# A change to a kernel

A Trainium2 kernel in raw Bass. Each change is traced through the code before it is run; then its result is given, and at the end why.

## The inputs

The reference program's inputs, by name, type and shape:

~~~text
x: float32 [2, 1024, 256]
cond_1024: float32 [2, 256]
L0_attn_Wq: float32 [256, 256]
L0_attn_Wk: float32 [256, 256]
L0_attn_Wv: float32 [256, 256]
L0_attn_conv_q: float32 [256, 4]
L0_attn_conv_k: float32 [256, 4]
L0_attn_conv_v: float32 [256, 4]
L0_attn_Wb: float32 [256, 4]
L0_attn_fir_s: float32 [256, 3]
L0_attn_fir_m: float32 [256, 15]
L0_attn_fir_l: float32 [256, 64]
L0_attn_gW1: float32 [5376, 512]
L0_attn_gb1: float32 [512]
L0_attn_gW2: float32 [512, 20]
L0_attn_gb2: float32 [20]
L0_attn_log_tau: float32 [4]
L0_attn_eps_logit: float32 [4, 5]
L0_attn_norm_w: float32 [64]
L0_attn_Wo: float32 [256, 256]
L0_cond2_W: float32 [256, 512]
L0_cond2_b: float32 [256]
L0_cond2_alpha: float32 [256]
L0_ffn_gate_w: float32 [8, 256]
L0_ffn_gate_b: float32 [8]
L0_ffn_w1: float32 [8, 1024, 256]
L0_ffn_b1: float32 [8, 1024]
L0_ffn_w2: float32 [8, 256, 1024]
L0_ffn_b2: float32 [8, 256]
~~~

## The kernel

This version passes the check below. Parts that the changes do not touch are left out, as marked.

~~~python
from collections import namedtuple
from contextlib import ExitStack
import numpy as np
import concourse.bass as bass
from concourse import mybir
F32 = mybir.dt.float32
ALU = mybir.AluOpType
ACT = mybir.ActivationFunctionType
AX = mybir.AxisListType
P = 128
B, T, D = 2, 1024, 256
C = D // P
J = C * B
H, DV = 4, 64
NP = 5
NS = 4
SUB = 4
# ... lines 18 to 22 left out
CH = 64
CHUNKS = T // CH
HF = 512
E, EH = 8, 1024
N = 512
SEG = 128
BLOCKS = B * T // P + E - 1
# ... lines 30 to 32 left out
def load_and_spike(nc, d, m):
    PARTS = 2
    TU = T // PARTS
    SU = TU * SUB
    UNITS = PARTS * J
    RING = J
    HALF = float(1.5 * 2 ** 23)
    I16 = mybir.dt.int16
    with ExitStack() as own:
        sb = lambda n, s, t=F32: own.enter_context(nc.sbuf_tensor("spike_" + n, s, t))
        sem = lambda n: m.early.enter_context(nc.semaphore("spike_" + n))
# ... lines 44 to 48 left out
        line = [sb(f"line{i}", [P, SUB, TU]) for i in range(2)]
# ... lines 50 to 64 left out
        CHUNKS = W_TILES // W_CHUNK
# ... lines 66 to 74 left out
        w_in = [sem(f"gate_w_in{i}") for i in range(2)]
# ... lines 76 to 257 left out
def project(nc, d, m):
    with ExitStack() as own:
        sb = lambda n, s: own.enter_context(nc.sbuf_tensor("proj_" + n, s, F32))
        sem = lambda n: m.whole.enter_context(nc.semaphore("proj_" + n))
# ... lines 262 to 281 left out
        UNITS = [(i, j) for i in range(3) for j in range(J)]
# ... lines 283 to 285 left out
        TILES = T // P
# ... lines 287 to 337 left out
        def _(act):
# ... lines 339 to 360 left out
            for e in range(2):
                for half in range(2):
                    to = m.beta[e * DV:(e + 1) * DV].rearrange("p (i h) (c b) -> p i h c b", h=2, b=B)
# ... lines 364 to 392 left out
def fir(nc, d, m):
    TILES = B * T // P
# ... lines 395 to 397 left out
    STEP = PER * G
    STEPS = D // STEP
    RING = 3
    S_TAPS = FIR[0]
    with ExitStack() as own:
        sb = lambda n, s: own.enter_context(nc.sbuf_tensor("fir_" + n, s, F32))
        sem = lambda n: m.whole.enter_context(nc.semaphore("fir_" + n))
# ... lines 405 to 408 left out
        v_bank, y_bank, z_bank, s_bank = (
            [own.enter_context(nc.psum_tensor(f"fir_{n}_bank{i}", [P, N], F32)) for i in range(2)] for n in "vyzs")
# ... lines 411 to 418 left out
        LONG_AT = (2, 1)
# ... lines 420 to 444 left out
        def _(pe):
            for i in range(V_BANKS):
                if i >= 2:
                    pe.wait_ge(vt_ready, i - 1)
                for w in range(2 * i, 2 * i + 2):
                    b, t0 = w // CHUNKS, w % CHUNKS * CH
# ... lines 451 to 466 left out
            def turned(n):
# ... lines 468 to 474 left out
            def short_turned(i):
# ... lines 476 to 478 left out
                for a in range(2 * i, 2 * i + 2):
                    b, t0 = divmod(a * P, T)
# ... lines 481 to 510 left out
        def _(dve):
# ... lines 512 to 524 left out
            for n in range(STEPS):
                dve.wait_ge(z_psum, n + 1)
                for f in range(2):
                    for half in range(2):
                        to = m.path[half * CH:(half + 1) * CH, :, LONG_AT[f], n * STEP:(n + 1) * STEP]
# ... lines 530 to 533 left out
def attend(nc, d, m):
    HALF = CHUNKS // 2
    CJ = HALF * J
    BLK = CH // 2
    PER = N // CH
    with ExitStack() as own:
        sb = lambda n, s: own.enter_context(nc.sbuf_tensor("delta_" + n, s, F32))
        sem = lambda n: m.whole.enter_context(nc.semaphore("delta_" + n))
# ... lines 542 to 546 left out
        top = sb("top", [P, CJ, BLK])
# ... lines 548 to 551 left out
        bank = lambda n: own.enter_context(nc.psum_tensor("delta_" + n, [P, N], F32))
# ... lines 553 to 575 left out
        def _(pe):
# ... lines 577 to 639 left out
            def change(n):
# ... lines 641 to 683 left out
        def _(act):
# ... lines 685 to 712 left out
            for n in range(CHUNKS):
# ... lines 714 to 724 left out
                for e in range(2):
                    to = m.path[hd(half), :, NP - 2, :].rearrange("p (b i) (c e v) -> p i e c b v", b=B, c=C, e=2)[:, i, e]
# ... lines 727 to 733 left out
        def _(dve):
            dve.wait_ge(upto_in, 16)
            GROW = 2 * (BLK - 1)
            def fetch(h):
                dve.wait_ge(raw_ready, RAWS * (h + 1))
                if h:
                    dve.wait_ge(inv_scaled, 1)
                for e in range(2):
                    for x in range(2):
                        nc.vector.transpose(below[blk(e, x)].rearrange("p i q -> p i q"),
                                            raw[h][blk(e, x), :, x * BLK:(x + 1) * BLK].rearrange("p n i -> p i n")
                                            ).then_inc(moved, 1)
                nc.vector.transpose(beta[:], m.beta[:, h * HALF:(h + 1) * HALF, :].rearrange("p n j -> p (n j)")
                                    ).then_inc(moved, 1)
                if h:
                    dve.wait_ge(tt_ready, 4)
                    dve.wait_ge(top_ready, 2)
                nc.vector.memset(inv[:], 0.0).then_inc(set_, 1)
                dve.wait_ge(set_, 2 * h + 1)
                nc.vector.memset(inv[:].rearrange("p i c -> p (i c)")[:, ::BLK + 1], 1.0).then_inc(set_, 1)
                dve.wait_ge(moved, 5 * (h + 1))
                nc.vector.tensor_tensor(below[:], below[:], beta[:].unsqueeze(2).broadcast_to([P, BLK, BLK]),
                                        ALU.mult).then_inc(scaled, 1)
                dve.wait_ge(scaled, h + 1)
                dve.wait_ge(set_, 2 * h + 2)
# ... lines 759 to 781 left out
            def local(n):
                dve.wait_ge(l_psum, n + 1)
                nc.vector.tensor_tensor(loc[n % 2][:], l_bank, upto[:].unsqueeze(1).broadcast_to([P, J, CH]),
                                        ALU.mult).then_inc(loc_ready, 1)
# ... lines 786 to 801 left out
def mix(nc, d, m):
    TILES = N // P
    CHUNKS = B * T // N
    PH = NP * H
    with ExitStack() as own:
        sb = lambda n, s: own.enter_context(nc.sbuf_tensor("mix_" + n, s, F32))
        sem = lambda n: m.whole.enter_context(nc.semaphore("mix_" + n))
# ... lines 809 to 816 left out
        b2 = sb("gb2r", [P, PH])
# ... lines 818 to 823 left out
        top = sb("top", [P, TILES * H])
# ... lines 825 to 831 left out
        hid_bank = [own.enter_context(nc.psum_tensor(f"hid_bank{i}", [P, N], F32)) for i in range(2)]
# ... lines 833 to 837 left out
        s = namedtuple("MixSemaphores", names)(*(sem("m_" + n) for n in names))
# ... lines 839 to 843 left out
        def _(sp):
            sp.dma_start(w1h[:], d.gW1[0:D, :].rearrange("(c p) n -> p c n", p=P)).then_inc(s.g_in, 16)
            sp.dma_start(w2[:], d.gW2.rearrange("(f p) n -> p f n", p=P)).then_inc(s.g_in, 16)
            sp.dma_start(wo[:], d.Wo.rearrange("(c p) n -> p c n", p=P)).then_inc(s.g_in, 16)
            for h in range(P // DV):
                sp.dma_start(nw[h * DV:(h + 1) * DV, :], d.norm_w.unsqueeze(1)).then_inc(s.g_in, 16)
            sp.dma_start(b2[:], d.gb2.partition_broadcast(P)).then_inc(s.g_in, 16)
            sp.dma_start(raw[:, 0, 0:H], d.log_tau.partition_broadcast(P)).then_inc(s.g_in, 16)
            sp.dma_start(raw[:, 1, :], d.eps_logit.rearrange("h p -> (h p)").partition_broadcast(P)).then_inc(s.g_in, 16)
            for c in range(C):
                sp.dma_start(m.xT[:, c * B:(c + 1) * B, :], d.xT[c * P:(c + 1) * P]).then_inc(s.x_in, 16)
            sp.wait_ge(s.w1s_scaled, 1)
            sp.dma_start(m.w1s[31:32, :], d.gb1.unsqueeze(0)).then_inc(s.gb1_in, 16)
        @block.gpsimd
        def _(pool):
# ... lines 859 to 863 left out
            def weigh(a):
# ... lines 865 to 868 left out
                nc.gpsimd.tensor_tensor(x, x, w, ALU.mult).then_inc(s.weighted, 1)
# ... lines 870 to 872 left out
        def _(act):
# ... lines 874 to 883 left out
            def gelu(n):
                act.wait_ge(s.st_psum, n + 1)
                nc.scalar.copy(st_t[:], st_bank[:]).then_inc(s.st_ready, 1)
                for f in range(HF // P):
                    act.wait_ge(s.hid_psum, 4 * n + f + 1)
                    nc.scalar.activation(gel[:, f, :], hid_bank[f % 2][:], ACT.Gelu).then_inc(s.gelu_ready, 1)
# ... lines 890 to 899 left out
            def turned_back(a):
                act.wait_ge(s.ot_psum, a + 1)
                k = a % TILES
                nc.scalar.copy(o_t[:, :, k * P:(k + 1) * P],
                               hid_bank[k % 2][:, 0:D].rearrange("p (c t) -> p c t", c=C)).then_inc(s.ot_ready, 1)
# ... lines 905 to 920 left out
        def _(pe):
            def hidden(n):
                b, t0 = where(n)
                pe.wait_ge(s.norm_ready, n + 1)
                pe.wait_ge(s.plain_sums, TILES * (n + 1))
                for k in range(TILES):
                    last = nc.tensor.transpose(st_bank[:, k * P:(k + 1) * P], st[n % 2][:, k, :], m.eye[:])
                last.then_inc(s.st_psum, 1)
                for f in range(HF // P):
                    if n or f >= 2:
                        pe.wait_ge(s.gelu_ready, 4 * n + f - 1)
                    for c in range(C):
                        nc.tensor.matmul(hid_bank[f % 2][:], w1h[:, c, f * P:(f + 1) * P],
                                         m.hs[:, c * B + b, t0:t0 + N], start=(c == 0), stop=False)
                    pe.wait_ge(s.st_ready, n + 1)
                    nc.tensor.matmul(hid_bank[f % 2][:], m.w1s[:, f * P:(f + 1) * P], st_t[:],
                                     start=False, stop=True).then_inc(s.hid_psum, 1)
            def logits(n):
# ... lines 939 to 943 left out
                last.then_inc(s.lg_psum, 1)
# ... lines 945 to 974 left out
        def _(dve):
            dve.wait_ge(s.g_in, LOADS * 16)
            nc.vector.tensor_scalar(m.w1s[0:96, :], m.w1s[0:96, :], 1.0 / DV, None, ALU.mult).then_inc(s.w1s_scaled, 1)
            nc.vector.tensor_scalar(wo[:].rearrange("p c n -> p (c n)"), wo[:].rearrange("p c n -> p (c n)"),
                                    nw[:], None, ALU.mult).then_inc(s.w1s_scaled, 1)
            nc.vector.tensor_scalar(tmp[:, 1, 0:H], raw[:, 0, 0:H], -1.0, None, ALU.mult).then_inc(s.small, 1)
# ... lines 981 to 991 left out
            nc.vector.tensor_copy(by_head(itau[:]), tmp[:, 0, 0:H].unsqueeze(2).broadcast_to([P, H, NP])).then_inc(s.small, 1)
            dve.wait_ge(s.soft_exp, 3)
            nc.vector.tensor_scalar(eps[:], tmp[:, 3, :], 0.2, None, ALU.mult).then_inc(s.small, 1)
            dve.wait_ge(s.small, 7)
            nc.vector.tensor_reduce(tmp[:, 1, 0:H], by_head(eps[:]), AX.X, ALU.add).then_inc(s.small, 1)
            dve.wait_ge(s.small, 8)
            nc.vector.tensor_scalar(tmp[:, 2, 0:H], tmp[:, 1, 0:H], -1.0, 1.0, ALU.mult, ALU.add).then_inc(s.small, 1)
            dve.wait_ge(s.small, 9)
            nc.vector.tensor_copy(by_head(keep[:]), tmp[:, 2, 0:H].unsqueeze(2).broadcast_to([P, H, NP])).then_inc(s.small, 1)
            dve.wait_ge(s.small, 10)
            dve.wait_ge(s.st_set, 4)
            dve.wait_ge(s.x_in, C * 16)
# ... lines 1004 to 1014 left out
            def scores(n):
# ... lines 1016 to 1018 left out
                dve.wait_ge(s.lg_psum, n + 1)
                nc.vector.tensor_tensor(rows(lg), st_bank[:, 0:TILES * PH].rearrange("p (t n) -> p t n", t=TILES),
                                        each(b2), ALU.add).then_inc(s.soft, 1)
                dve.wait_ge(s.soft, SOFT * n + 1)
                nc.vector.tensor_tensor(rows(lg), rows(lg), each(itau), ALU.mult).then_inc(s.soft, 1)
                dve.wait_ge(s.soft, SOFT * n + 2)
                nc.vector.tensor_reduce(top[:], flat, AX.X, ALU.max).then_inc(s.soft, 1)
                dve.wait_ge(s.soft, SOFT * n + 3)
                nc.vector.tensor_tensor(flat, flat, top[:].unsqueeze(2).broadcast_to([P, TILES * H, NP]),
                                        ALU.subtract).then_inc(s.shifted, 1)
            def probs(n):
# ... lines 1030 to 1033 left out
                nc.vector.tensor_reduce(top[:], flat(lg), AX.X, ALU.add).then_inc(s.soft, 1)
                dve.wait_ge(s.soft, SOFT * n + 4)
                nc.vector.reciprocal(top[:], top[:]).then_inc(s.soft, 1)
                dve.wait_ge(s.soft, SOFT * n + 5)
                nc.vector.tensor_tensor(flat(lg), flat(lg), top[:].unsqueeze(2).broadcast_to([P, TILES * H, NP]),
                                        ALU.mult).then_inc(s.soft, 1)
                dve.wait_ge(s.soft, SOFT * n + 6)
                nc.vector.tensor_tensor(rows(lg), rows(lg), each(keep), ALU.mult).then_inc(s.shifted, 1)
# ... lines 1042 to 1050 left out
            def squares(n):
                dve.wait_ge(s.mixed, TILES * (n + 1))
                nc.vector.tensor_tensor(o2[:], o[:], o[:], ALU.mult).then_inc(s.squared, 1)
# ... lines 1054 to 1056 left out
            def normed(n):
# ... lines 1058 to 1061 left out
                nc.vector.tensor_tensor(x, x, rs[:].unsqueeze(2).broadcast_to([P, TILES * H, DV]),
                                        ALU.mult).then_inc(s.on_ready, 1)
            def residual(n):
                b, t0 = where(n)
# ... lines 1066 to 1084 left out
def recur(nc, d, m):
    SWEEPS, TOL = 8, 4e-6
    HALVES = T // N
    UNITS = B * HALVES * C
    ALL = SWEEPS * UNITS
    with ExitStack() as own:
        sb = lambda n, s: own.enter_context(nc.sbuf_tensor("recur_" + n, s, F32))
        sem = lambda n: m.whole.enter_context(nc.semaphore("recur_" + n))
        wg = sb("wg", [P, 2 * C, D])
# ... lines 1094 to 1099 left out
        other = sb("h_other", [P, J, 1 + T])
        step = sb("step", [P, UNITS, N])
        rest = sb("rest", [P, UNITS, N])
        change = sb("change", [P, UNITS, N])
        worst = sb("worst", [P, UNITS])
        fine = sb("fine", [P, UNITS])
# ... lines 1106 to 1115 stand in the diff
        state = (m.h, other)
        RING = 4
        a_bank = bank[:RING]
        j_bank = bank[RING:]
        LAG_F, LAG_R, LAG_SCAN, LAG_ADD = 1, 1, 2, 3
        def unit(u):
            bn, c = divmod(u % UNITS, C)
            b, n = divmod(bn, HALVES)
            return b, n * N, c
        def before(u):
            b, t0, c = unit(u)
            return state[u // UNITS % 2][:, c * B + b, t0:t0 + N]
        def at(u):
            b, t0, c = unit(u)
            return state[u // UNITS % 2][:, c * B + b, 1 + t0:1 + t0 + N]
        def after(u):
            b, t0, c = unit(u)
            return state[(u // UNITS + 1) % 2][:, c * B + b, 1 + t0:1 + t0 + N]
        block = own.enter_context(nc.Block())
        @block.sync
        def _(sp):
            sp.dma_start(wg[:], d.wgT.rearrange("(k p) n -> p k n", p=P)).then_inc(s.w_in, 16)
# ... lines 1138 to 1161 stand in the diff
                if u >= RING:
                    pe.wait_ge(s.f_ready, u - RING + 1)
                nc.tensor.matmul(out, m.eye[:], zw[:, c * B + b, t0:t0 + N], start=True, stop=False)
                pe.wait_ge(s.h_ready, u - u % C + C)
                for k in range(C):
                    last = nc.tensor.matmul(out, wg[:, k, c * P:(c + 1) * P],
                                            state[u // UNITS % 2][:, k * B + b, t0:t0 + N], start=False,
                                            stop=(k == C - 1))
                last.then_inc(s.a_psum, 1)
            pe.wait_ge(s.fine_ready, 1)
            nc.tensor.matmul(bank[0][:, 0:UNITS], m.ones[:], fine[:], start=True, stop=True).then_inc(s.fine_psum, 1)
            pe.wait_ge(s.verdict, 3)
            apart = pe.value_load(found_int[0:1, 0:1], min_val=0, max_val=1)
            with pe.If(apart > 0):
                with pe.Fori(0, T) as t:
                    pe.wait_ge(s.seq_h, t + 1)
                    for c in range(C):
                        for k in range(C):
                            last = nc.tensor.matmul(bank[0][:, c * B:(c + 1) * B], wg[:, k, c * P:(c + 1) * P],
                                                    m.h[:, k * B:(k + 1) * B, bass.ds(t, 1)].rearrange("p b o -> p (b o)"),
# ... lines 1182 to 1185 left out
        def _(act):
            act.wait_ge(s.w_in, W_IN)
            for u in range(UNITS):
                b, t0, c = unit(u)
                j = c * B + b
                nc.scalar.activation(m.h[:, j, 1 + t0:1 + t0 + N], m.xT[:, j, t0:t0 + N], ACT.Tanh,
                                     scale=0.5).then_inc(s.h_ready, 1)
            for u in range(UNITS):
                b, t0, c = unit(u)
# ... lines 1195 to 1201 stand in the diff
                nc.scalar.activation(a_bank[u % RING][:], a_bank[u % RING][:], ACT.Sigmoid).then_inc(s.g_ready, 1)
            def value(u):
                act.wait_ge(s.u_ready, u + 1)
                nc.scalar.activation(step[:, u % UNITS, :], a_bank[u % RING][:], ACT.Tanh).then_inc(s.f_ready, 1)
            def slope(u):
                c = u % C
# ... lines 1208 to 1211 left out
                nc.scalar.activation(out, step[:, u % UNITS, :], ACT.Square).then_inc(s.sq_ready, 1)
# ... lines 1213 to 1222 left out
            apart = act.value_load(found_int[0:1, 0:1], min_val=0, max_val=1)
            with act.If(apart > 0):
                with act.Fori(0, T) as t:
# ... lines 1226 to 1228 left out
                    nc.scalar.activation(m.h[:, :, bass.ds(t + 1, 1)].rearrange("p j o -> p (j o)"), one[:, 2, :],
# ... lines 1230 to 1232 left out
        def _(pool):
            pool.wait_ge(s.h_ready, UNITS)
            def residual(u):
                pool.wait_ge(s.f_ready, u + 1)
                nc.gpsimd.tensor_tensor(rest[:, u % UNITS, :], step[:, u % UNITS, :], at(u),
                                        ALU.subtract).then_inc(s.res_ready, 1)
            def move(u):
                pool.wait_ge(s.change_ready, u + 1)
                nc.gpsimd.tensor_tensor(after(u), at(u), change[:, u % UNITS, :], ALU.add).then_inc(s.h_ready, 1)
            for u in range(ALL + LAG_ADD):
                if LAG_R <= u < ALL + LAG_R:
                    residual(u - LAG_R)
                if u >= LAG_ADD:
# ... lines 1246 to 1262 stand in the diff
                dve.wait_ge(s.g_ready, u + 1)
                nc.vector.tensor_tensor(x, x, m.xT[:, c * B + b, t0:t0 + N], ALU.mult).then_inc(s.gz_ready, 1)
                dve.wait_ge(s.gz_ready, u + 1)
                nc.vector.scalar_tensor_tensor(x, before(u), leak[:, c:c + 1], x, ALU.mult, ALU.add).then_inc(s.u_ready, 1)
            def solve(u):
                b, t0, c = unit(u)
                r = u % UNITS
                first = 0.0 if t0 == 0 else change[:, r - C, N - 1:N]
                dve.wait_ge(s.j_ready, u + 1)
                dve.wait_ge(s.res_ready, u + 1)
                if t0:
                    dve.wait_ge(s.change_ready, u - C + 1)
                nc.vector.tensor_tensor_scan(change[:, r, :], j_bank[u % RING][:], rest[:, r, :], first,
                                             ALU.mult, ALU.add).then_inc(s.change_ready, 1)
# ... lines 1277 to 1288 left out
            nc.vector.tensor_reduce(found[:, 0:1], bank[0][:, 0:UNITS], AX.X, ALU.add).then_inc(s.verdict, 1)
# ... lines 1290 to 1294 left out
            dve.wait_ge(s.h_ready, UNITS + ALL)
            apart = dve.value_load(found_int[0:1, 0:1], min_val=0, max_val=1)
            with dve.If(apart > 0):
                nc.vector.tensor_copy(one[:, 0, :], m.h[:, :, 0]).then_inc(s.seq_h, 1)
                at_t = lambda x, t: x[:, :, bass.ds(t, 1)].rearrange("p j o -> p (j o)")
                with dve.Fori(0, T) as t:
                    dve.wait_ge(s.seq_h, t + 1)
                    nc.vector.tensor_tensor(one[:, 2, :], at_t(m.h, t), leak_j[:], ALU.mult).then_inc(s.seq_hl, 1)
                    dve.wait_ge(s.seq_psum, t + 1)
                    nc.vector.tensor_tensor(one[:, 0, :], bank[0][:, 0:J], at_t(zw, t), ALU.add).then_inc(s.seq_a, 1)
                    dve.wait_ge(s.seq_g, t + 1)
                    nc.vector.tensor_tensor(one[:, 1, :], one[:, 1, :], at_t(m.xT, t), ALU.mult).then_inc(s.seq_u, 1)
# ... lines 1307 to 1310 left out
def experts(nc, d, m, out):
    TOK = B * T
    TILES = TOK // P
    K2 = EH // P
    with ExitStack() as own:
        sb = lambda n, s: own.enter_context(nc.sbuf_tensor("moe_" + n, s, F32))
        sem = lambda n: m.whole.enter_context(nc.semaphore("moe_" + n))
        I32 = mybir.dt.int32
        w2 = sb("w2", [P, E, K2, D])
        b1 = sb("b1", [P, E, K2])
        b2 = sb("b2", [P, E, D])
        gw = sb("gw", [P, C, E])
        gb = sb("gb", [P, E])
        order = sb("order", [P, E])
# ... lines 1325 to 1330 stand in the diff
        total = sb("total", [P, TILES, E])
        cum = sb("cum", [P, TILES + 1, E])
        more = sb("more", [P, E, TILES])
        nblk = sb("nblk", [P, E])
# ... lines 1335 to 1363 stand in the diff
            b, t0 = divmod(a * P, T)
            off = x.shape[2] - T
            return x[:, c * B + b, off + t0:off + t0 + P]
        @block.sync
# ... lines 1368 to 1409 stand in the diff
            for a in range(TILES):
                for c in range(C):
                    last = nc.tensor.matmul(y_bank[:, a * E:(a + 1) * E], tokens(m.h, a, c), gw[:, c, :],
                                            start=(c == 0), stop=(c == C - 1))
            last.then_inc(s.lg_psum, 1)
            def turn(a):
                if a >= 2:
                    pe.wait_ge(s.row_ready, a - 1)
                for c in range(C):
                    last = nc.tensor.transpose(tr_bank[a % 2][:, c * P:(c + 1) * P], tokens(m.h, a, c), m.eye[:])
                last.then_inc(s.turned, 1)
            for a in range(RING):
                turn(a)
            pe.wait_ge(s.r, 4)
            flat = hot[:].rearrange("p a e -> p (a e)")
            nc.tensor.matmul(hid_bank[0][:, 0:TILES * E], before[:], flat, start=True, stop=True)
# ... lines 1426 to 1448 stand in the diff
                last.then_inc(s.y_psum, 1)
            def turn_hidden(g):
                for n in range(2):
                    pe.wait_ge(s.hid_ready, g * 2 + (n + 1))
                    for k in range(K2 // 2):
                        kk = n * (K2 // 2) + k
# ... lines 1455 to 1488 stand in the diff
                act.wait_ge(s.turned, a + 1)
# ... lines 1490 to 1507 stand in the diff
            nc.vector.tensor_tensor(lg[:], y_bank[:, 0:TILES * E].rearrange("p (a e) -> p a e", e=E), wide(gb),
                                    ALU.add).then_inc(s.r, 1)
            dve.wait_ge(s.r, 1)
            nc.vector.tensor_reduce(top[:], lg[:], AX.X, ALU.max).then_inc(s.r, 1)
            dve.wait_ge(s.r, 2)
            nc.vector.tensor_tensor(lg[:], lg[:], top[:].unsqueeze(2).broadcast_to([P, TILES, E]),
                                    ALU.is_equal).then_inc(s.r, 1)
            dve.wait_ge(s.r, 3)
            nc.vector.tensor_tensor(lg[:], lg[:], wide(order), ALU.mult).then_inc(s.picked, 1)
            dve.wait_ge(s.picked, 1)
            nc.vector.tensor_reduce(top[:], lg[:], AX.X, ALU.max).then_inc(s.picked, 1)
            dve.wait_ge(s.picked, 2)
            nc.vector.tensor_tensor(hot[:], lg[:], top[:].unsqueeze(2).broadcast_to([P, TILES, E]),
                                    ALU.is_equal).then_inc(s.r, 1)
            dve.wait_ge(s.count_psum, 1)
            nc.vector.tensor_copy(total[:], hid_bank[1][:, 0:TILES * E].rearrange("p (a e) -> p a e", e=E)).then_inc(s.r, 1)
# ... lines 1524 to 1529 left out
            nc.vector.tensor_tensor(more[:], cum[:, TILES, :].unsqueeze(2).broadcast_to([P, E, TILES]),
                                    edges[:].unsqueeze(1).broadcast_to([P, E, TILES]), ALU.is_gt).then_inc(s.r, 1)
            dve.wait_ge(s.r, n + 1)
            nc.vector.tensor_reduce(nblk[:], more[:], AX.X, ALU.add).then_inc(s.r, 1)
# ... lines 1534 to 1539 left out
            nc.vector.scalar_tensor_tensor(place[:], wide(first), float(P), cum[:, 0:TILES, :], ALU.mult,
                                           ALU.add).then_inc(s.r, 1)
            dve.wait_ge(s.r, n + 1)
            nc.vector.tensor_tensor(place[:], place[:], hid_bank[0][:, 0:TILES * E].rearrange("p (a e) -> p a e", e=E),
                                    ALU.add).then_inc(s.r, 1)
            dve.wait_ge(s.r, n + 2)
            nc.vector.tensor_tensor(place[:], place[:], hot[:], ALU.mult).then_inc(s.r, 1)
# ... lines 1547 to 1595 stand in the diff
    row, col = i[:, None], i[None, :]
    upto = -(row[:, 0:1] % CH <= col[0:1, 0:CH]).astype(np.float32)
    pick = np.zeros((P, 2 * P), np.float32)
    pick[0:DV, P] = 1
    pick[DV:P, P + 32] = 1
    spread = np.zeros((48, 4 * C * B, P), np.float32)
    for g in range(4 * C * B):
        spread[g, g, 0:DV] = 1
        spread[32 + g, g, DV:P] = 1
    return {"c_eye": eye, "c_pick": pick, "c_spread": spread, "c_upto": upto,
# ... lines 1606 to 1611 stand in the diff
    at = np.arange(P)[:, None] - CH - np.arange(CH)[None, :] + k - 1
    inside = (at >= 0) & (at < k)
    return np.where(inside, taps[:, np.clip(at, 0, k - 1)], np.float32(0)).transpose(1, 0, 2)
def layer_kernel(nc, ins, out):
    d = namedtuple("Inputs", ins)(**ins)
    with ExitStack() as ctx:
        def sb(name, shape, life=ctx):
            return life.enter_context(nc.sbuf_tensor(name, shape, F32))
# ... lines 1620 to 1622 left out
        m.eye = sb("eye", [P, P])
# ... lines 1624 to 1627 left out
        m.xT = sb("xT", [P, J, T])
        consts_in = ctx.enter_context(nc.semaphore("consts_in"))
        with ExitStack() as attn:
            m.w1s = sb("w1s", [P, HF], attn)
            m.hs = sb("hs", [P, J, T], attn)
            with nc.Block() as block:
                @block.sync
                def _(sp):
                    sp.dma_start(m.eye[:], d.c_eye).then_inc(consts_in, 16)
# ... lines 1637 to 1644 left out
            m.path = sb("path", [P, B * T // P, NP, D], attn)
# ... lines 1646 to 1648 left out
                m.k = sb("k", [P, J, T], delta)
                m.beta = sb("beta", [P, CHUNKS, J], delta)
                project(nc, d, m)
                m.early.close()
                fir(nc, d, m)
                attend(nc, d, m)
# ... lines 1655 to 1662 stand in the diff
         "gb2", "log_tau", "eps_logit", "norm_w", "Wo"]
def kernel(**inputs):
    import numpy as _np
    import concourse.bacc as _bacc
    from concourse import mybir as _mybir
    from concourse.bass_utils import run_bass_kernel_spmd as _run
# ... lines 1669 to 1672 left out
    lay["xT"] = a["x"].transpose(2, 0, 1)
# ... lines 1674 to 1680 left out
    lay["b1"] = a["L0_ffn_b1"].reshape(E, EH // P, P).transpose(2, 0, 1)
    lay["w2T"] = a["L0_ffn_w2"].transpose(0, 2, 1)
    lay["b2"] = a["L0_ffn_b2"]
    lay.update(constants())
    nc = _bacc.Bacc("TRN2", target_bir_lowering=False, num_devices=1)
    arrays, ins = {}, {}
    for name, v in lay.items():
        v = _np.ascontiguousarray(v)
        arrays[f"in_{name}"] = v
        ins[name] = nc.dram_tensor(f"in_{name}", v.shape, _mybir.dt.from_np(v.dtype), kind="ExternalInput").ap()
# ... lines 1691 to 1693 left out
~~~

## The check

Each version is built for the chip and then run in the instruction-level simulator with its race detector on. The run must end, and the outputs must be finite and agree with the reference within bounds. A version can fail by a data race, a semaphore race, a deadlock, NaN or inf, wrong values, a read of memory that it has not written, or a refusal by the build. The simulator fills memory that was never written with NaN and refuses most reads of bytes that still belong to an earlier tile. The race detector takes semaphore waits and drains, with what follows from them, as order. Queue order serves between TensorE's matmuls and transposes, except in the row-tile case below; on another engine it does not order a compute instruction's write after an earlier compute instruction's read, whatever the distance. It also counts as data races, when nothing orders them, two engines on one PSUM bank and 32-partition quadrant, reads included; two matmuls from different row tiles of one tiling mode into one bank and quadrant; and two Pool instructions in which different Q7 cores both read or both write the same 16 partitions, the cores being counted from each operand's start partition. A wait on an engine's compute instruction covers its earlier compute instructions. Most reads of SBUF or PSUM bytes last written under another tensor's name are refused, padding included.

## Change 1, to the kernel above

~~~diff
--- before.py
+++ after.py
@@ -1106,10 +1106,9 @@
         found = sb("found5", [P, 2])
         one = sb("one_step", [P, 3, J])
         start = sb("h_start", [P, C, B])
-        zero = sb("zero_row", [P, D])
         found_int = own.enter_context(nc.sbuf_tensor("found5_int", [1, 1], mybir.dt.int32))
         bank = [own.enter_context(nc.psum_tensor(f"r_bank{i}", [P, N], F32)) for i in range(8)]
-        names = ("w_in", "ahead", "leaks", "zw_psum", "zw_ready", "h_ready", "a_psum", "g_ready", "gz_ready",
+        names = ("w_in", "ahead", "turned", "turned_out", "rows_out", "leaks", "zw_psum", "zw_ready", "h_ready", "a_psum", "g_ready", "gz_ready",
                  "u_ready", "f_ready", "sq_ready", "j_ready", "res_ready", "change_ready", "worst_ready",
                  "fine_ready", "fine_psum", "verdict", "seq_h", "seq_psum", "seq_a", "seq_g", "seq_u", "seq_hl")
         s = namedtuple("RecurSemaphores", names)(*(sem(n) for n in names))
@@ -1138,24 +1137,33 @@
             sp.dma_start(bias[:], d.bg).then_inc(s.w_in, 16)
             sp.dma_start(alpha[:], d.alpha).then_inc(s.w_in, 16)
             sp.dma_start(start[:], d.condT.rearrange("(c p) b -> p c b", p=P)).then_inc(s.w_in, 16)
+            for i in range(UNITS):
+                sp.wait_ge(s.turned_out, i + 1)
+                sp.dma_start(m.z_rows[2 * i * P:2 * (i + 1) * P, :].rearrange("(a p) n -> p a n", p=P),
+                             change[:, i, :].rearrange("p (a n) -> p a n", n=D)).then_inc(s.rows_out, 16)
             for e in range(E):
                 sp.dma_start(m.w1[:, e], d.w1T[e].rearrange("(c p) n -> p c n", p=P)).then_inc(s.ahead, 16)
-            sp.wait_ge(s.leaks, 1)
-            sp.dma_start(m.slots_in.rearrange("(k p) n -> p k n", p=P),
-                         zero[:].unsqueeze(1).broadcast_to([P, BLOCKS, D])).then_inc(s.ahead, 16)
-            sp.wait_ge(s.ahead, 16 * (E + 1))
+            sp.wait_ge(s.ahead, 16 * E)
         W_IN = 16 * 4
         @block.tensor
         def _(pe):
+            for i in range(UNITS):
+                for a in range(2 * i, 2 * i + 2):
+                    b, t0 = divmod(a * P, T)
+                    for c in range(C):
+                        at_c = a % 2 * D + c * P
+                        last = nc.tensor.transpose(bank[i][:, at_c:at_c + P], m.xT[:, c * B + b, t0:t0 + P], m.eye[:])
+                last.then_inc(s.turned, 1)
             pe.wait_ge(s.w_in, W_IN)
             for u in range(UNITS):
                 b, t0, c = unit(u)
+                pe.wait_ge(s.turned_out, u + 1)
                 for k in range(C):
                     last = nc.tensor.matmul(bank[u][:], wg[:, C + k, c * P:(c + 1) * P], m.xT[:, k * B + b, t0:t0 + N],
                                             start=(k == 0), stop=(k == C - 1))
                 last.then_inc(s.zw_psum, 1)
             pe.wait_ge(s.zw_ready, UNITS)
-            pe.wait_ge(s.leaks, 6)
+            pe.wait_ge(s.leaks, 5)
             for u in range(ALL):
                 b, t0, c = unit(u)
                 out = a_bank[u % RING][:]
@@ -1195,7 +1203,7 @@
                 act.wait_ge(s.zw_psum, u + 1)
                 nc.scalar.activation(zw[:, c * B + b, t0:t0 + N], bank[u][:], ACT.Identity,
                                      bias=bias[:, c:c + 1]).then_inc(s.zw_ready, 1)
-            act.wait_ge(s.leaks, 3)
+            act.wait_ge(s.leaks, 2)
             act.wait_ge(s.zw_ready, UNITS)
             def sigmoid(u):
                 act.wait_ge(s.a_psum, u + 1)
@@ -1246,17 +1254,20 @@
                     move(u - LAG_ADD)
         @block.vector
         def _(dve):
-            nc.vector.memset(zero[:], 0.0).then_inc(s.leaks, 1)
+            for i in range(UNITS):
+                dve.wait_ge(s.turned, i + 1)
+                nc.vector.tensor_copy(change[:, i, :], bank[i][:]).then_inc(s.turned_out, 1)
             dve.wait_ge(s.w_in, W_IN)
             nc.vector.tensor_scalar(leak[:], alpha[:], -1.0, 1.0, ALU.mult, ALU.add).then_inc(s.leaks, 1)
-            dve.wait_ge(s.leaks, 2)
+            dve.wait_ge(s.leaks, 1)
             nc.vector.tensor_scalar(leak_neg[:], leak[:], -1.0, None, ALU.mult).then_inc(s.leaks, 1)
             nc.vector.tensor_copy(leak_j[:].rearrange("p (c b) -> p c b", b=B),
                                   leak[:].unsqueeze(2).broadcast_to([P, C, B])).then_inc(s.leaks, 1)
             for x in state:
                 nc.vector.tensor_copy(x[:, :, 0], start[:].rearrange("p c b -> p (c b)")).then_inc(s.leaks, 1)
-            dve.wait_ge(s.leaks, 6)
+            dve.wait_ge(s.leaks, 5)
             dve.wait_ge(s.h_ready, UNITS)
+            dve.wait_ge(s.rows_out, 16 * UNITS)
             def argument(u):
                 b, t0, c = unit(u)
                 x = a_bank[u % RING][:]
@@ -1325,6 +1336,9 @@
         before = sb("before", [P, P])
         edges = sb("edges", [P, TILES])
         ids = sb("ids", [P, BLOCKS])
+        starts = sb("starts", [P, BLOCKS + 1])
+        line = sb("line", [P, P])
+        token = sb("token", [P, TILES])
         lg = sb("x_lg", [P, TILES, E])
         top = sb("x_top", [P, TILES])
         hot = sb("hot", [P, TILES, E])
@@ -1335,29 +1349,36 @@
         first = sb("first", [P, E])
         place = sb("place", [P, TILES, E])
         slot = sb("slot", [P, TILES])
-        slot_i = own.enter_context(nc.sbuf_tensor("slot_i", [P, TILES], I32))
+        reached = sb("reached", [P, TILES, BLOCKS + 1])
+        in_block = sb("in_block", [P, TILES, 2, BLOCKS])
+        at_line = sb("at_line", [P, TILES])
+        on_line = sb("on_line", [P, TILES, P])
+        empty = sb("empty", [P, BLOCKS])
+        slot_token = own.enter_context(nc.sbuf_tensor("slot_token", [P, BLOCKS], I32))
         upto = sb("upto", [P, BLOCKS, E])
         eid = sb("eid", [P, BLOCKS])
         eid_i = own.enter_context(nc.sbuf_tensor("eid_i", [1, BLOCKS], I32))
         RING = 4
         row = sb("row", [P, RING, D])
-        xin = sb("xin", [P, D])
+        xin = [sb(f"xin{i}", [P, D]) for i in range(2)]
+        zin = [sb(f"zin{i}", [P, D]) for i in range(2)]
         xt = sb("xt", [P, C, P])
         hid = sb("hid", [P, EH])
         ht = sb("ht", [P, K2, P])
-        y = sb("y", [P, D])
+        y = [sb(f"y{i}", [P, D]) for i in range(2)]
         tr_bank = [own.enter_context(nc.psum_tensor(f"x_tr{i}", [P, N], F32)) for i in range(2)]
         hid_bank = [own.enter_context(nc.psum_tensor(f"x_hid{i}", [P, N], F32)) for i in range(2)]
         x_bank = own.enter_context(nc.psum_tensor("x_x", [P, D], F32))
         y_bank = own.enter_context(nc.psum_tensor("x_y", [P, D], F32))
-        names = ("small_in", "w2_in", "b2_in", "lg_psum", "r", "count_psum", "slots_ready", "eid_ready", "turned",
-                 "row_ready", "picked", "x_psum", "xt_ready", "hid_psum", "hid_ready", "ht_psum", "ht_ready",
-                 "y_psum", "y_ready", "y_out", "z_psum", "sum_ready")
+        names = ("small_in", "w2_in", "b2_in", "cleared", "lg_psum", "r", "count_psum", "slots_ready", "slot_psum",
+                 "tokens_ready", "eid_ready", "turned", "row_ready", "picked", "x_psum", "xt_ready", "hid_psum", "hid_ready",
+                 "ht_psum", "ht_ready", "y_psum", "y_half", "y_ready")
         s = namedtuple("ExpertSemaphores", names)(*(sem(n) for n in names))
         row_out = [sem(f"row_out{i}") for i in range(RING)]
-        row_in = [sem(f"row_in{i}") for i in range(RING)]
-        x_in, row_done = sem("x_in"), sem("row_done")
-        SMALL = 7
+        x_in = [sem(f"x_in{i}") for i in range(2)]
+        z_in = [sem(f"z_in{i}") for i in range(2)]
+        y_done = [sem(f"y_done{i}") for i in range(2)]
+        SMALL = 10
         out_rows = out.rearrange("b t d -> (b t) d")
         block = own.enter_context(nc.Block())
         def tokens(x, a, c):
@@ -1368,42 +1389,48 @@
         def _(sp):
             sp.dma_start(gw[:], d.gate_wT.rearrange("(c p) e -> p c e", p=P)).then_inc(s.small_in, 16)
             sp.dma_start(gb[:], d.gate_b.partition_broadcast(P)).then_inc(s.small_in, 16)
-            sp.dma_start(order[:], d.c_order).then_inc(s.small_in, 16)
-            sp.dma_start(before[:], d.c_before).then_inc(s.small_in, 16)
-            sp.dma_start(edges[:], d.c_edges).then_inc(s.small_in, 16)
-            sp.dma_start(ids[:], d.c_ids).then_inc(s.small_in, 16)
-            sp.dma_start(b1[:], d.b1).then_inc(s.small_in, 16)
+            for to, x in ((order, d.c_order), (before, d.c_before), (edges, d.c_edges), (ids, d.c_ids),
+                          (starts, d.c_starts), (line, d.c_line), (token, d.c_tokens), (b1, d.b1)):
+                sp.dma_start(to[:], x).then_inc(s.small_in, 16)
             for e in range(E):
                 sp.dma_start(w2[:, e], d.w2T[e].rearrange("(k p) n -> p k n", p=P)).then_inc(s.w2_in, 16)
             sp.dma_start(b2[:], d.b2.rearrange("e n -> (e n)").partition_broadcast(P)).then_inc(s.b2_in, 16)
-            for i in range(RING):
-                sp.wait_ge(row_out[i], 16 * (TILES // RING))
-            sp.dma_start(xin[:], m.slots_in[0:P, :]).then_inc(x_in, 16)
-            with sp.Fori(1, BLOCKS) as g:
-                sp.wait_ge(s.x_psum, g)
-                sp.dma_start(xin[:], m.slots_in[bass.ds(g * P, P), :]).then_inc(x_in, 16)
-            for a in range(TILES):
-                sp.wait_ge(s.sum_ready, a + 1)
-                sp.dma_start(out_rows[a * P:(a + 1) * P, :], row[:, a % RING, :]).then_inc(row_done, 16)
-            sp.wait_ge(row_done, 16 * TILES)
         @block.gpsimd
         def _(pool):
-            pool.wait_ge(s.slots_ready, 1)
-            for a in range(TILES):
-                pool.wait_ge(s.row_ready, a + 1)
-                nc.gpsimd.indirect_dma_start(
-                    out=m.slots_in, out_offset=bass.IndirectOffsetOnAxis(ap=slot_i[:, a:a + 1], axis=0),
-                    in_=row[:, a % RING, :], in_offset=None).then_inc(row_out[a % RING], 16)
-            with pool.Fori(0, BLOCKS) as g:
+            for x in (*xin, *zin):
+                nc.gpsimd.memset(x[:], 0.0).then_inc(s.cleared, 1)
+            pool.wait_ge(s.cleared, 4)
+            pool.wait_ge(s.tokens_ready, 1)
+            for i in range(RING):
+                pool.wait_ge(row_out[i], 16 * (TILES // RING))
+            slots = lambda g: bass.IndirectOffsetOnAxis(ap=slot_token[:, g:g + 1], axis=0)
+            def fetch_x(g):
+                if g >= BLOCKS:
+                    return
+                if g >= 2:
+                    pool.wait_ge(s.x_psum, g - 1)
+                nc.gpsimd.indirect_dma_start(out=xin[g % 2][:], out_offset=None, in_=m.h_rows, in_offset=slots(g),
+                                             bounds_check=TOK - 1, oob_is_err=False).then_inc(x_in[g % 2], 16)
+            def fetch_z(g):
+                if g >= BLOCKS:
+                    return
+                if g >= 2:
+                    pool.wait_ge(s.y_half, g - 1)
+                nc.gpsimd.indirect_dma_start(out=zin[g % 2][:], out_offset=None, in_=m.z_rows, in_offset=slots(g),
+                                             bounds_check=TOK - 1, oob_is_err=False).then_inc(z_in[g % 2], 16)
+            fetch_x(0)
+            fetch_x(1)
+            fetch_z(0)
+            fetch_z(1)
+            fetch_x(2)
+            for g in range(BLOCKS):
+                fetch_x(g + 3)
                 pool.wait_ge(s.y_ready, g + 1)
-                nc.gpsimd.dma_start(m.slots_out[bass.ds(g * P, P), :], y[:]).then_inc(s.y_out, 16)
-            pool.wait_ge(s.y_out, 16 * BLOCKS)
-            for a in range(TILES):
-                if a >= RING and a % RING == 0:
-                    pool.wait_ge(row_done, 16 * a)
-                nc.gpsimd.indirect_dma_start(
-                    out=row[:, a % RING, :], out_offset=None, in_=m.slots_out,
-                    in_offset=bass.IndirectOffsetOnAxis(ap=slot_i[:, a:a + 1], axis=0)).then_inc(row_in[a % RING], 16)
+                nc.gpsimd.indirect_dma_start(out=out_rows, out_offset=slots(g), in_=y[g % 2][:], in_offset=None,
+                                             bounds_check=TOK - 1, oob_is_err=False).then_inc(y_done[g % 2], 16)
+                fetch_z(g + 2)
+            for i in range(2):
+                pool.wait_ge(y_done[i], 16 * ((BLOCKS + 1 - i) // 2))
         @block.tensor
         def _(pe):
             pe.wait_ge(s.small_in, SMALL * 16)
@@ -1426,23 +1453,34 @@
             nc.tensor.matmul(hid_bank[1][:, 0:TILES * E], m.ones[:], flat, start=True, stop=True).then_inc(s.count_psum, 1)
             for a in range(RING, TILES):
                 turn(a)
+            pe.wait_ge(s.slots_ready, 2)
+            for a in range(TILES):
+                last = nc.tensor.matmul(x_bank[:, 0:2 * BLOCKS], on_line[:, a, :],
+                                        in_block[:, a].rearrange("p n g -> p (n g)"), start=(a == 0), stop=(a == TILES - 1))
+            last.then_inc(s.slot_psum, 1)
             pe.wait_ge(s.row_ready, TILES)
             pe.wait_ge(s.eid_ready, 1)
-            pe.wait_ge(s.w2_in, 16 * E)
+            pe.wait_ge(s.tokens_ready, 1)
             def turn_in(g):
-                pe.wait_ge(x_in, g * 16 + 16)
+                pe.wait_ge(x_in[g % 2], (g // 2 + 1) * 16)
+                if g:
+                    pe.wait_ge(s.xt_ready, g)
                 for c in range(C):
-                    last = nc.tensor.transpose(x_bank[:, c * P:(c + 1) * P], xin[:, c * P:(c + 1) * P], m.eye[:])
+                    last = nc.tensor.transpose(x_bank[:, c * P:(c + 1) * P], xin[g % 2][:, c * P:(c + 1) * P], m.eye[:])
                 last.then_inc(s.x_psum, 1)
             def hidden(g, e):
                 pe.wait_ge(s.xt_ready, g + 1)
                 for n in range(EH // N):
+                    if g:
+                        pe.wait_ge(s.hid_ready, 2 * (g - 1) + n + 1)
                     for c in range(C):
                         last = nc.tensor.matmul(hid_bank[n][:], xt[:, c, :], m.w1[:, bass.ds(e, 1), c, n * N:(n + 1) * N].rearrange("p o n -> p (o n)"),
                                                 start=(c == 0), stop=(c == C - 1))
                     last.then_inc(s.hid_psum, 1)
             def output(g, e):
                 pe.wait_ge(s.ht_ready, g * K2 + K2)
+                if g:
+                    pe.wait_ge(s.y_half, g)
                 for k in range(K2):
                     last = nc.tensor.matmul(y_bank[:], ht[:, k, :],
                                             w2[:, bass.ds(e, 1), k, :].rearrange("p o n -> p (o n)"), start=(k == 0), stop=(k == K2 - 1))
@@ -1455,34 +1493,19 @@
                         last = nc.tensor.transpose(tr_bank[n][:, k * P:(k + 1) * P], hid[:, kk * P:(kk + 1) * P], m.eye[:])
                     last.then_inc(s.ht_psum, 1)
             def expert(g):
-                return pe.value_load(eid_i[0:1, bass.ds(g, 1)], min_val=0, max_val=E - 1)
-            LAST = BLOCKS - 1
+                return pe.value_load(eid_i[0:1, g:g + 1], min_val=0, max_val=E - 1)
             turn_in(0)
             hidden(0, expert(0))
             turn_in(1)
             turn_hidden(0)
-            hidden(1, expert(1))
-            turn_in(2)
-            output(0, expert(0))
-            turn_hidden(1)
-            with pe.Fori(2, LAST) as g:
+            pe.wait_ge(s.w2_in, 16 * E)
+            for g in range(1, BLOCKS):
                 hidden(g, expert(g))
-                turn_in(g + 1)
-                pe.wait_ge(s.y_ready, g - 1)
+                if g + 1 < BLOCKS:
+                    turn_in(g + 1)
                 output(g - 1, expert(g - 1))
                 turn_hidden(g)
-            hidden(LAST, expert(LAST))
-            pe.wait_ge(s.y_ready, LAST - 1)
-            output(LAST - 1, expert(LAST - 1))
-            turn_hidden(LAST)
-            pe.wait_ge(s.y_ready, LAST)
-            output(LAST, expert(LAST))
-            for a in range(TILES):
-                if a >= 2:
-                    pe.wait_ge(s.sum_ready, a - 1)
-                for c in range(C):
-                    last = nc.tensor.transpose(hid_bank[a % 2][:, c * P:(c + 1) * P], tokens(m.xT, a, c), m.eye[:])
-                last.then_inc(s.z_psum, 1)
+            output(BLOCKS - 1, expert(BLOCKS - 1))
         @block.scalar
         def _(act):
             for a in range(TILES):
@@ -1490,18 +1513,19 @@
                 if a >= RING:
                     act.wait_ge(row_out[a % RING], 16 * (a // RING))
                 nc.scalar.copy(row[:, a % RING, :], tr_bank[a % 2][:, 0:D]).then_inc(s.row_ready, 1)
+                act.wait_ge(s.row_ready, a + 1)
+                act.dma_start(m.h_rows[a * P:(a + 1) * P, :], row[:, a % RING, :]).then_inc(row_out[a % RING], 16)
             act.wait_ge(s.eid_ready, 1)
-            with act.Fori(0, BLOCKS) as g:
-                e = act.value_load(eid_i[0:1, bass.ds(g, 1)], min_val=0, max_val=E - 1)
+            for g in range(BLOCKS):
+                e = act.value_load(eid_i[0:1, g:g + 1], min_val=0, max_val=E - 1)
+                if g:
+                    act.wait_ge(s.y_psum, g)
                 for k in range(K2):
                     act.wait_ge(s.ht_psum, g * 2 + (k // (K2 // 2) + 1))
                     nc.scalar.activation(ht[:, k, :], tr_bank[k // (K2 // 2)][:, k % (K2 // 2) * P:(k % (K2 // 2) + 1) * P],
                                          ACT.Relu, bias=b1[:, bass.ds(e, 1), k]).then_inc(s.ht_ready, 1)
         @block.vector
         def _(dve):
-            def step(n, ins):
-                ins.then_inc(s.r, 1)
-                dve.wait_ge(s.r, n)
             wide = lambda x: x[:].unsqueeze(1).broadcast_to([P, TILES, E])
             dve.wait_ge(s.small_in, SMALL * 16)
             dve.wait_ge(s.lg_psum, 1)
@@ -1547,49 +1571,67 @@
             dve.wait_ge(s.r, n + 3)
             nc.vector.tensor_reduce(slot[:], place[:], AX.X, ALU.add).then_inc(s.r, 1)
             dve.wait_ge(s.r, n + 4)
-            nc.vector.tensor_copy(slot_i[:], slot[:]).then_inc(s.slots_ready, 1)
+            nc.vector.tensor_tensor(reached[:], slot[:].unsqueeze(2).broadcast_to([P, TILES, BLOCKS + 1]),
+                                    starts[:].unsqueeze(1).broadcast_to([P, TILES, BLOCKS + 1]), ALU.is_ge).then_inc(s.r, 1)
+            dve.wait_ge(s.r, n + 5)
+            nc.vector.tensor_tensor(in_block[:, :, 1, :], reached[:, :, 0:BLOCKS], reached[:, :, 1:],
+                                    ALU.subtract).then_inc(s.r, 1)
+            nc.vector.tensor_reduce(top[:], reached[:], AX.X, ALU.add).then_inc(s.r, 1)
+            dve.wait_ge(s.r, n + 7)
+            nc.vector.scalar_tensor_tensor(at_line[:], top[:], float(-P), slot[:], ALU.mult, ALU.add).then_inc(s.r, 1)
+            nc.vector.tensor_tensor(in_block[:, :, 0, :], in_block[:, :, 1, :],
+                                    token[:].unsqueeze(2).broadcast_to([P, TILES, BLOCKS]), ALU.mult).then_inc(s.slots_ready, 1)
+            dve.wait_ge(s.r, n + 8)
+            nc.vector.tensor_scalar(at_line[:], at_line[:], float(P), None, ALU.add).then_inc(s.r, 1)
+            dve.wait_ge(s.r, n + 9)
+            nc.vector.tensor_tensor(on_line[:], at_line[:].unsqueeze(2).broadcast_to([P, TILES, P]),
+                                    line[:].unsqueeze(1).broadcast_to([P, TILES, P]), ALU.is_equal).then_inc(s.slots_ready, 1)
             nc.vector.tensor_tensor(upto[:], first[:].unsqueeze(1).broadcast_to([P, BLOCKS, E]),
                                     ids[:].unsqueeze(2).broadcast_to([P, BLOCKS, E]), ALU.is_le).then_inc(s.r, 1)
-            dve.wait_ge(s.r, n + 5)
+            dve.wait_ge(s.r, n + 10)
             nc.vector.tensor_reduce(eid[:], upto[:], AX.X, ALU.add).then_inc(s.r, 1)
-            dve.wait_ge(s.r, n + 6)
+            dve.wait_ge(s.r, n + 11)
             nc.vector.tensor_scalar(eid[:], eid[:], -1.0, None, ALU.add).then_inc(s.r, 1)
-            dve.wait_ge(s.r, n + 7)
+            dve.wait_ge(s.r, n + 12)
             nc.vector.tensor_copy(eid_i[:], eid[0:1, :]).then_inc(s.eid_ready, 1)
+            dve.wait_ge(s.slot_psum, 1)
+            nc.vector.tensor_scalar(empty[:], x_bank[:, BLOCKS:2 * BLOCKS], float(-2 * TOK), float(2 * TOK), ALU.mult,
+                                    ALU.add).then_inc(s.r, 1)
+            dve.wait_ge(s.r, n + 13)
+            nc.vector.tensor_tensor(empty[:], empty[:], x_bank[:, 0:BLOCKS], ALU.add).then_inc(s.r, 1)
+            dve.wait_ge(s.r, n + 14)
+            nc.vector.tensor_copy(slot_token[:], empty[:]).then_inc(s.tokens_ready, 1)
             dve.wait_ge(s.eid_ready, 1)
             dve.wait_ge(s.b2_in, 16)
             def x_out(g):
                 dve.wait_ge(s.x_psum, g + 1)
+                if g:
+                    dve.wait_ge(s.hid_psum, 2 * g)
                 nc.vector.tensor_copy(xt[:], x_bank[:].rearrange("p (c t) -> p c t", c=C)).then_inc(s.xt_ready, 1)
             def hid_out(g):
                 for n in range(2):
                     dve.wait_ge(s.hid_psum, g * 2 + (n + 1))
+                    if g:
+                        dve.wait_ge(s.ht_psum, 2 * (g - 1) + n + 1)
                     nc.vector.tensor_copy(hid[:, n * N:(n + 1) * N], hid_bank[n][:]).then_inc(s.hid_ready, 1)
-            def y_out(g, wait_store):
-                e = dve.value_load(eid_i[0:1, bass.ds(g, 1)], min_val=0, max_val=E - 1)
+            def y_out(g):
+                e = dve.value_load(eid_i[0:1, g:g + 1], min_val=0, max_val=E - 1)
                 dve.wait_ge(s.y_psum, g + 1)
-                if wait_store:
-                    dve.wait_ge(s.y_out, g * 16)
-                nc.vector.tensor_tensor(y[:], y_bank[:], b2[:, bass.ds(e, 1), :].rearrange("p o n -> p (o n)"),
+                dve.wait_ge(z_in[g % 2], (g // 2 + 1) * 16)
+                if g >= 2:
+                    dve.wait_ge(y_done[g % 2], g // 2 * 16)
+                nc.vector.tensor_tensor(y[g % 2][:], y_bank[:], zin[g % 2][:], ALU.add).then_inc(s.y_half, 1)
+                dve.wait_ge(s.y_half, g + 1)
+                nc.vector.tensor_tensor(y[g % 2][:], y[g % 2][:], b2[:, bass.ds(e, 1), :].rearrange("p o n -> p (o n)"),
                                         ALU.add).then_inc(s.y_ready, 1)
             x_out(0)
-            hid_out(0)
-            x_out(1)
-            hid_out(1)
-            x_out(2)
-            y_out(0, False)
-            with dve.Fori(2, BLOCKS - 1) as g:
+            for g in range(BLOCKS):
                 hid_out(g)
-                x_out(g + 1)
-                y_out(g - 1, True)
-            hid_out(BLOCKS - 1)
-            y_out(BLOCKS - 2, True)
-            y_out(BLOCKS - 1, True)
-            for a in range(TILES):
-                dve.wait_ge(s.z_psum, a + 1)
-                dve.wait_ge(row_in[a % RING], 16 * (a // RING + 1))
-                nc.vector.tensor_tensor(row[:, a % RING, :], hid_bank[a % 2][:, 0:D], row[:, a % RING, :],
-                                        ALU.add).then_inc(s.sum_ready, 1)
+                if g + 1 < BLOCKS:
+                    x_out(g + 1)
+                if g:
+                    y_out(g - 1)
+            y_out(BLOCKS - 1)
 def constants():
     eye = np.eye(P, dtype=np.float32)
     i = np.arange(P)
@@ -1606,6 +1648,9 @@
             "c_before": (row < col).astype(np.float32),
             "c_edges": np.tile(P * np.arange(B * T // P, dtype=np.float32), (P, 1)),
             "c_ids": np.tile(np.arange(BLOCKS, dtype=np.float32), (P, 1)),
+            "c_starts": np.tile(P * np.arange(BLOCKS + 1, dtype=np.float32), (P, 1)),
+            "c_line": np.tile(np.arange(P, dtype=np.float32), (P, 1)),
+            "c_tokens": (P * np.arange(B * T // P, dtype=np.float32)[None, :] + np.arange(P)[:, None]).astype(np.float32),
             "c_order": np.tile(np.arange(E, 0, -1, dtype=np.float32), (P, 1))}
 def bands(taps):
     k = taps.shape[1]
@@ -1655,8 +1700,8 @@
             mix(nc, d, m)
         m.h = sb("h", [P, J, 1 + T])
         m.w1 = sb("w1", [P, E, C, EH])
-        m.slots_in = nc.dram_tensor("slots_in", (BLOCKS * P, D), F32).ap()
-        m.slots_out = nc.dram_tensor("slots_out", (BLOCKS * P, D), F32).ap()
+        m.z_rows = nc.dram_tensor("z_rows", (B * T, D), F32).ap()
+        m.h_rows = nc.dram_tensor("h_rows", (B * T, D), F32).ap()
         recur(nc, d, m)
         experts(nc, d, m, out)
 _ATTN = ["Wq", "Wk", "Wv", "conv_q", "conv_k", "conv_v", "Wb", "fir_s", "fir_m", "fir_l", "gW1", "gb1", "gW2",
~~~

### Trace

1. The hunks in order.
- recur names: `zero` is dropped; `turned`, `turned_out`, `rows_out` are added.
- recur sync: stores of `change[:, i]` to `m.z_rows`; the zero fill of `slots_in` is gone; the `ahead` wait is now 16*E.
- recur tensor: transposes of `m.xT` into `bank[i]`, a `turned_out` wait, `leaks` 5.
- recur scalar: `leaks` 2.
- recur vector: eight copies bank to `change`, renumbered `leaks`, a `rows_out` wait.
- experts buffers: routing tensors; two each of `xin`, `zin`, `y`; new semaphores; SMALL 10.
- experts sync: loads only.
- experts gpsimd: memsets, gathers from `h_rows` and `z_rows`, scatter to `out_rows`.
- experts tensor: slot matmul, unrolled loop.
- experts scalar: stores of `row` to `h_rows`, a `y_psum` wait.
- experts vector: slot inversion, unrolled pipeline.
- Constants: `c_starts`, `c_line`, `c_tokens`. Two DRAM tensors are replaced.

2. recur transposes. UNITS = 2*2*2 = 8. For i=0, a=0,1 fill columns 0..511 of bank 0; i=3 takes a=6,7 (b=0, t0=768,896); i=7 takes a=14,15 (b=1, t0=768,896). `turned` i+1 precedes the DVE copy of bank i. Can PE overwrite bank u early with the zw matmul? `pe.wait_ge(s.turned_out, u + 1)` stands before it. The store rearranges 256 rows to [128,2,256], matching the two halves of `change[:, i]`, and all 2048 rows get written.

3. Could `solve` overwrite `change` during a store? `dve.wait_ge(s.rows_out, 16 * UNITS)` demands all 128, so no partial count can mislead; the Trainium skill's DMA page warns that only the full count proves landing. `leaks` increments are leak 1, leak_neg 2, leak_j 3, states 4 and 5: waits of 1, 2 and 5 agree.

4. SBUF space in experts, in bytes per partition. Eye and ones (taking ones as [P,P]) 1024; xT 16384; h 16400; w1 65536; w2 65536; b1 256; b2 8192; gw, gb, order 128. Running total 173456. before 512, edges 64, ids 92, starts 96, line 512, token 64: 174796. lg 512, top 64, hot 512, total 512, cum 544, more 512, nblk and first 64, place 512, slot 64: 178092. reached 1536, in_block 2944, at_line 64, on_line 8192, empty and slot_token 184: 191012. upto 736, eid and eid_i 184, row 4096: 196028. xin and zin 4096, xt 1024, hid and ht 8192, y 2048: 211388. The Trainium skill's SBUF page gives about 208 KiB usable, 212992. About 1.6 KB remains; lines 1624 to 1627 are left out, so something larger there is a residual risk. The printed sum fits.

5. Slot inversion and the `s.r` numbers. The slot reduce makes n+4, `reached` n+5, in_block[1] n+6, top n+7, at_line n+8, then n+9, upto n+10, eid n+11 and n+12, empty n+13 and n+14. Each consuming wait names the producer's number. Values: for slot 300, starts 0,128,256 are reached, top=3, at_line=300-384+128=44, block 2. The last start, 24th, is 2944, above any slot, so block 22 is delimited. `top` is overwritten; its earlier reader made r 4, long waited for.

6. The matmul gives [line, (n g)], 46 columns of `x_bank`, one group over 16 tiles in a single bank. A filled slot has count 1: -4096+4096+token. An empty one has 4096, above `bounds_check=TOK - 1`, hence skipped. PE waits `slots_ready` 2, which follows in_block's both planes. Is `x_bank` overwritten by `turn_in(0)` while DVE reads it? `tokens_ready` follows n+14, hence both reads; PE waits for it.

7. Skipped rows: would PE read unwritten `xin`? `memset` on all four buffers, then `pool.wait_ge(s.cleared, 4)`, then the gathers. Later skipped rows keep finite old rows of the same tensor, and their results are not scattered because the same index is out of bounds. Ten loads match SMALL: gw, gb and eight in the loop.

8. h_rows. ACT copies `row[a%4]`, waits `row_ready` a+1, starts the store. Reuse at a=4 waits `row_out[0]` 16; a=15 waits `row_out[3]` 48. Pool waits 64 on all four before any gather. This is its own completion count per slot, so no mixed increments.

9. Pipeline hazards, taken by buffer.
- `xin`: fetch_x(2) waits x_psum 1, turn_in(0) done; fetch_x(22) waits 21, turn_in(20).
- `x_bank`: turn_in(g) waits xt_ready g.
- `xt`: x_out(g) waits hid_psum 2g, hidden(g-1) done.
- `hid_bank[n]`: hidden(1) waits hid_ready 1 and 2.
- `hid` halves: hid_out(1) waits ht_psum 1 and 2, and kk = n*4+k stays in half n.
- `ht`: ACT at g waits y_psum g.
- `tr_bank`: turn_hidden(g) follows output(g-1), which waits ht_ready 8g, all ACT reads of the previous block.
- `y_bank`: output(g) waits y_half g.
- `zin`: fetch_z(g) waits y_half g-1.
- `y`: y_out(2) waits y_done[0] 16, y_out(22) waits 176, eleven scatters of even blocks 0..20.
The in-place b2 add waits y_half g+1.

10. Does the order close a cycle? Pool at g=0: fetch_x(3) needs turn_in(1), issued in the prologue. It then waits y_ready 1, needing output(0), issued by PE after hidden(1) and turn_in(2); xin for 2 came from fetch_x(2). turn_in(2) needs xt_ready 2; DVE gives x_out(1) at loop g=0 after hid_psum 2. hidden(2) needs xt_ready 3, from x_out(2), before y_out(0) in DVE order. output(1) needs y_half 1, from y_out(0), whose inputs are ready. Middle g=10: Pool waiting on y_ready 11 has fetched x to 13 and z to 11; PE needs turn_in(12) before output(10). Last: fetch guards stop at 23, output(22) has ht_ready 184 and y_half 22. Final waits on `y_done` are 12*16 and 11*16, matching 12 even and 11 odd blocks. No cycle appears.

11. Remaining places. Could `expert(g)` weights be unready? `w2_in` is waited before the loop, ahead of output(0); `b2_in` precedes y_out; w1 was waited by recur's sync. Scatters of neighbouring blocks touch distinct rows, since each token holds one slot. The removed `slots_out`, `y_out`, `row_in`, `z_psum` and `sum_ready` have no printed wait left. The `step` helper is removed; the printed code calls no such helper, and lines 1524 to 1539 are partly left out. Pool writes SBUF only; DVE takes one PSUM input in each of its instructions. x_bank and y_bank are 1 KiB each, and whether the allocator gives them separate banks is not printed; x_out(g+1) against output(g-1) is equally unordered in the earlier loop (there PE waited only on `y_ready`), so that version's pass requires separate banks.

12. Residual sum: z_rows copies `m.xT` before anything in recur's printed lines could alter it, and those lines only read it; y + z + b2 equals the earlier sum.

13. Weighing. No fault was found in the printed lines. The riskiest new access is the gather into `zin`/`xin` with skipped rows, closed by `pool.wait_ge(s.cleared, 4)` and the per-slot semaphores. SBUF tightness is the chief remaining doubt. A pass is expected.

Verdict before the run: it passes the check (chance of passing: 79 in 100).

### Result

The version passed the check. It also gave the right result on a Trainium2 chip.

## Why change 1 passed

A near version deadlocked:

~~~text
DeadlockException: Deadlock detected!
simulate(): machine quiescent with 5 timeline(s) still parked — deadlock:
  Core 0: PE waits for PL, PL waits for DVE, DVE waits for PE.
  The program has branches, so an instruction said to be still to come may never run.
  Core 0: PE is stuck at I-7058 (EventSemaphore, just before kernel.py:1460): moe_x_in0 (Sem109) is 16 and must be >= 32. PL I-6603 (DMACopy, kernel.py:1409) would add 16, but comes 3 instructions after I-6598, where PL is stuck; 10 more instructions would add to it.
[cut]
~~~

From that version to this one (the hunks that bear on the fault; 2 others are left out):

~~~diff
--- before.py
+++ after.py
@@ -1403,24 +1404,32 @@
             for i in range(RING):
                 pool.wait_ge(row_out[i], 16 * (TILES // RING))
-            def fetch(g):
-                slots = bass.IndirectOffsetOnAxis(ap=slot_token[:, g:g + 1], axis=0)
+            slots = lambda g: bass.IndirectOffsetOnAxis(ap=slot_token[:, g:g + 1], axis=0)
+            def fetch_x(g):
+                if g >= BLOCKS:
+                    return
                 if g >= 2:
                     pool.wait_ge(s.x_psum, g - 1)
-                nc.gpsimd.indirect_dma_start(out=xin[g % 2][:], out_offset=None, in_=m.h_rows, in_offset=slots,
+                nc.gpsimd.indirect_dma_start(out=xin[g % 2][:], out_offset=None, in_=m.h_rows, in_offset=slots(g),
                                              bounds_check=TOK - 1, oob_is_err=False).then_inc(x_in[g % 2], 16)
+            def fetch_z(g):
+                if g >= BLOCKS:
+                    return
                 if g >= 2:
                     pool.wait_ge(s.y_half, g - 1)
-                nc.gpsimd.indirect_dma_start(out=zin[g % 2][:], out_offset=None, in_=m.z_rows, in_offset=slots,
+                nc.gpsimd.indirect_dma_start(out=zin[g % 2][:], out_offset=None, in_=m.z_rows, in_offset=slots(g),
                                              bounds_check=TOK - 1, oob_is_err=False).then_inc(z_in[g % 2], 16)
-            fetch(0)
-            fetch(1)
+            fetch_x(0)
+            fetch_x(1)
+            fetch_z(0)
+            fetch_z(1)
+            fetch_x(2)
             for g in range(BLOCKS):
+                fetch_x(g + 3)
                 pool.wait_ge(s.y_ready, g + 1)
-                slots = bass.IndirectOffsetOnAxis(ap=slot_token[:, g:g + 1], axis=0)
-                nc.gpsimd.indirect_dma_start(out=out_rows, out_offset=slots, in_=y[g % 2][:], in_offset=None,
-                                             bounds_check=TOK - 1, oob_is_err=False).then_inc(s.y_out, 16)
-                if g + 2 < BLOCKS:
-                    fetch(g + 2)
-            pool.wait_ge(s.y_out, 16 * BLOCKS)
+                nc.gpsimd.indirect_dma_start(out=out_rows, out_offset=slots(g), in_=y[g % 2][:], in_offset=None,
+                                             bounds_check=TOK - 1, oob_is_err=False).then_inc(y_done[g % 2], 16)
+                fetch_z(g + 2)
+            for i in range(2):
+                pool.wait_ge(y_done[i], 16 * ((BLOCKS + 1 - i) // 2))
         @block.tensor
         def _(pe):
~~~

The likeliest break was the Pool queue, which issues gathers and scatters in one sequence. PE's first loop trip runs `turn_in(g + 1)`, that is `turn_in(2)`, before `output(0)`. `turn_in(2)` waits for `x_in[0]` at 32, so the gather of block 2 must be issued before Pool parks on `y_ready` 1.

The passing version does this. `fetch_x(2)` precedes the loop and needs only `x_psum` 1, from `turn_in(0)`. `fetch_x(g + 3)` precedes `pool.wait_ge(s.y_ready, g + 1)` and needs `x_psum` g+2, from `turn_in(g + 1)`, which PE issues before `output(g)`.

The near version's `fetch(g + 2)` stood after the `y_ready` wait and the scatter. Block 2's gather therefore waited for `y_out(0)`, which needs `output(0)`, which PE issues after `turn_in(2)`. The message shows this: `moe_x_in0` is 16 and must be 32, the DMA that would add 16 (I-6603) comes after the place where PL is stuck (I-6598), and the cycle is PE, PL, DVE.

The z gather may stay after the scatter, since block g+2's z rows are first waited for in `y_out(g + 2)`, which DVE issues after `y_out(g)`; its own wait, `y_half` g+1, is already met once `y_ready` g+1 is.

The rule comes from the code's waits and each engine's program order, and the message confirms it.

The trace in hindsight. The forecast was right. Step 10 decided it: it placed block 2's x gather before Pool's wait for `y_ready` 1 and followed trips 0, 10 and 22. No step's conclusion is false. Step 11 is loosely worded: Pool's queue also scatters to `out_rows` in DRAM, and DVE takes at most one PSUM input per instruction, many taking none. Recounted: waits 184 and 22 for `output(22)`, final counts 12*16 and 11*16, and 211388 bytes all hold. Step 4 guessed the shape of ones and rested on left-out lines; step 11 inferred separate banks for `x_bank` and `y_bank` from the earlier version's pass. The build and the race detector's silence settle both doubts for this version: the space fits, and no bank conflict was reported.

To carry over. When gathers and scatters share one issuing queue in a software pipeline, compare how many blocks ahead the consumer reads before it produces the output with how many gathers are issued before the queue waits on that output.
